# Fused value-weight product moved from set-up into the first pipeline iteration, with reordered start-up loads and a reworked mixing tail for the last block

A Trainium2 kernel in raw Bass, reviewed for correctness before it was run.

## The reference

~~~python
import numpy as np
import jax
import jax.numpy as jnp
def _softmax(x, axis=-1):
    return jax.nn.softmax(x, axis=axis)
def _gelu(x):
    return jax.nn.gelu(x, approximate=True)
def _silu(x):
    return jax.nn.silu(x)
def _sigmoid(x):
    return jax.nn.sigmoid(x)
def _layernorm(x, axis=-1, eps=1e-05):
    m = jnp.mean(x, axis=axis, keepdims=True)
    v = jnp.var(x, axis=axis, keepdims=True)
    return (x - m) / jnp.sqrt(v + eps)
def _scatter_add(tgt, idx, src, axis=0):
    return tgt.at[idx].add(src)
def _segment_sum(src, seg, n):
    return jax.ops.segment_sum(src, seg, n)
kernel_name = 'mk_adj_resnorm_d2_adj_r2_c2de1d'
def setup_inputs(seed: int=0):
    np.random.seed(seed)
    _w = jnp.asarray
    def _rec_inputs():
        import jax
        import jax.numpy as jnp
        _gk = jax.random.key(seed)
        x = 7.22e-05 + 1 * jax.random.normal(jax.random.fold_in(_gk, 1), (128, 64, 512), jnp.float32)
        _a = jax.random.bernoulli(jax.random.fold_in(_gk, 2), 0.0625, (64, 64))
        _a = jnp.logical_or(_a, jnp.swapaxes(_a, -1, -2))
        _a = jnp.logical_or(_a, jnp.eye(64, dtype=bool))
        _af = _a.astype(jnp.float32)
        adj = _af
        return (x, adj)
    x, adj = _rec_inputs()
    def _L0_gnn_setup():
        import jax, jax.numpy as jnp
        import numpy as np
        EPS = 1e-08
        def _row_stochastic_causal(A, causal_mask):
            A = A * causal_mask
            deg = jnp.maximum(A.sum(axis=-1, keepdims=True), EPS)
            return A / deg
        key = jax.random.key(seed)
        k = jax.random.split(key, 5)
        B, N, D = (4, 1024, 512)
        s = 1.0 / np.sqrt(D)
        h = jax.random.normal(k[0], (B, N, D), dtype=jnp.float32)
        W_lang = jax.random.normal(k[1], (D, D), dtype=jnp.float32) * s
        W_grav = jax.random.normal(k[2], (D, D), dtype=jnp.float32) * s
        W_V = jax.random.normal(k[3], (D, D), dtype=jnp.float32) * s
        W_O = jax.random.normal(k[4], (D, D), dtype=jnp.float32) * s
        causal_mask = jnp.tril(jnp.ones((N, N), dtype=jnp.float32))
        gate_logit = jnp.zeros((), jnp.float32)
        log_sigma = jnp.zeros((), jnp.float32)
        return {'h': h, 'causal_mask': causal_mask, 'W_lang': W_lang, 'W_grav': W_grav, 'W_V': W_V, 'W_O': W_O, 'gate_logit': gate_logit, 'log_sigma': log_sigma}
    _L0_gnn_all = _L0_gnn_setup()
    _L0_gnn_in = {k: v for k, v in _L0_gnn_all.items() if k in ('W_lang', 'W_grav', 'W_V', 'W_O', 'gate_logit', 'log_sigma')}
    del _L0_gnn_all
    def _L1_gnn_setup():
        import jax, jax.numpy as jnp
        import numpy as np
        DIM = 199
        K_HOP = 3
        def _khop_support(n, k):
            A = np.eye(n, dtype=np.float64)
            idx = np.arange(n)
            A[idx, (idx + 1) % n] = 1.0
            A[(idx + 1) % n, idx] = 1.0
            S = np.linalg.matrix_power(A, k)
            return (S > 0).astype(np.float32)
        key = jax.random.key(seed)
        kx, kk = jax.random.split(key)
        batch, n, f = (128, DIM, 512)
        x = jax.random.normal(kx, (batch, n, f), dtype=jnp.float32)
        support = jnp.asarray(_khop_support(n, K_HOP))
        limit = float(np.sqrt(6.0 / (n + n)))
        kernel = jax.random.uniform(kk, (n, n), minval=-limit, maxval=limit, dtype=jnp.float32)
        bias = jnp.zeros((f,), dtype=jnp.float32)
        return {'x': x, 'support': support, 'kernel': kernel, 'bias': bias}
    _L1_gnn_all = _L1_gnn_setup()
    _L1_gnn_in = {k: v for k, v in _L1_gnn_all.items() if k in ('bias',)}
    del _L1_gnn_all
    return {'x': x, 'adj': adj, 'L0_gnn_W_lang': _L0_gnn_in['W_lang'], 'L0_gnn_W_grav': _L0_gnn_in['W_grav'], 'L0_gnn_W_V': _L0_gnn_in['W_V'], 'L0_gnn_W_O': _L0_gnn_in['W_O'], 'L0_gnn_gate_logit': _L0_gnn_in['gate_logit'], 'L0_gnn_log_sigma': _L0_gnn_in['log_sigma'], 'L1_gnn_bias': _L1_gnn_in['bias']}
def reference(x, adj, L0_gnn_W_lang, L0_gnn_W_grav, L0_gnn_W_V, L0_gnn_W_O, L0_gnn_gate_logit, L0_gnn_log_sigma, L1_gnn_bias):
    import jax
    import jax.numpy as jnp
    def _L0_gnn_ref(h, causal_mask, W_lang, W_grav, W_V, W_O, gate_logit, log_sigma):
        import jax, jax.numpy as jnp
        import numpy as np
        EPS = 1e-08
        def _row_stochastic_causal(A, causal_mask):
            A = A * causal_mask
            deg = jnp.maximum(A.sum(axis=-1, keepdims=True), EPS)
            return A / deg
        z_l = jnp.einsum('bnd,ed->bne', h, W_lang)
        z_g = jnp.einsum('bnd,ed->bne', h, W_grav)
        v = jnp.einsum('bnd,ed->bne', h, W_V)
        N = h.shape[-2]
        not_eye = 1.0 - jnp.eye(N, dtype=h.dtype)
        zn = z_l / jnp.maximum(jnp.linalg.norm(z_l, axis=-1, keepdims=True), EPS)
        A_l = jnp.maximum(jnp.einsum('bnd,bmd->bnm', zn, zn), 0.0) * not_eye
        sq = jnp.sum(z_g * z_g, axis=-1, keepdims=True)
        d2 = jnp.maximum(sq + jnp.swapaxes(sq, -1, -2) - 2.0 * jnp.einsum('bnd,bmd->bnm', z_g, z_g), 0.0)
        sigma = jnp.exp(log_sigma)
        A_g = jnp.exp(-d2 / (2.0 * sigma * sigma)) * not_eye
        K_l = _row_stochastic_causal(A_l, causal_mask)
        K_g = _row_stochastic_causal(A_g, causal_mask)
        w_l = jax.nn.sigmoid(gate_logit)
        K = w_l * K_l + (1.0 - w_l) * K_g
        out = jnp.einsum('bnm,bmd->bnd', K, v)
        return jnp.einsum('bnd,ed->bne', out, W_O)
    def _L1_gnn_ref(x, support, kernel, bias):
        import jax, jax.numpy as jnp
        import numpy as np
        DIM = 199
        K_HOP = 3
        def _khop_support(n, k):
            A = np.eye(n, dtype=np.float64)
            idx = np.arange(n)
            A[idx, (idx + 1) % n] = 1.0
            A[(idx + 1) % n, idx] = 1.0
            S = np.linalg.matrix_power(A, k)
            return (S > 0).astype(np.float32)
        W = support * kernel
        out = jnp.einsum('bnf,nm->bmf', x, W)
        out = out + bias
        return out
    x = _layernorm(x + _L0_gnn_ref(x, adj, L0_gnn_W_lang, L0_gnn_W_grav, L0_gnn_W_V, L0_gnn_W_O, L0_gnn_gate_logit, L0_gnn_log_sigma), axis=-1)
    x = _layernorm(x + _L1_gnn_ref(x, adj, adj, L1_gnn_bias), axis=-1)
    return x
_drawn_inputs = setup_inputs
def setup_inputs(seed=0):
    import zlib
    import numpy as np
    out = dict(_drawn_inputs(seed))
    spreads = {'L1_gnn_bias': (0.0, 0.1)}
    factors = {}
    for name, (base, spread) in spreads.items():
        noise = np.random.default_rng([zlib.crc32(name.encode()), seed]).standard_normal(out[name].shape)
        drawn = base * np.exp(spread * noise) if base else spread * noise
        out[name] = jnp.asarray(drawn.astype(out[name].dtype))
    for name, factor in factors.items():
        out[name] = (out[name] * factor).astype(out[name].dtype)
    return out
~~~

## The kernel before

This version passed the check below.

Parts that the change does not touch are left out, as marked.

~~~python
from contextlib import ExitStack
import concourse.bass as bass
from concourse import mybir
GRAPHS, NODES, DIM = 128, 64, 512
PART = 128
TOKENS = GRAPHS * NODES
BLOCK = 512
NB = TOKENS // BLOCK
TPB = BLOCK // PART
DC = DIM // PART
TRI = DC * (DC + 1) // 2
FILLS = 2 * DC + TPB
RING = 4
EPS = 1e-8
LN_EPS = 1e-5
(SUM_A, SUM_B, DIAG, SQ, SQ_MAX, GRAV_ROWS, DIAG_R, COS_ROWS, DIAG_LO, DIST, COS, A_LANG, A_GRAV,
 DEG, DEG_MAX, DEG_INV, FACTOR, SCALED, K_A, K_B) = range(1, 21)
ATTN_STEPS = 20
def tri(i, j):
    return (i * DC - i * (i - 1) // 2 + (j - i)) * PART
def build(nc, x, xT, adj, w_lang, w_grav, w_v, w_oT, gate, log_sigma, bias, consts, out):
    fp32, fp32r = mybir.dt.float32, mybir.dt.float32r
    ALU, ACT, AX = mybir.AluOpType, mybir.ActivationFunctionType, mybir.AxisListType
    x_blk = x.rearrange("(s t p) d -> s p t d", t=TPB, p=PART)
    out_blk = out.rearrange("(s t p) d -> s p t d", t=TPB, p=PART)
    with ExitStack() as ctx:
        def sb(name, shape, dt=fp32):
            return ctx.enter_context(nc.sbuf_tensor(name, shape, dt))
        def sem(name):
            return ctx.enter_context(nc.semaphore(name))
# ... lines 31 to 42 left out
        PT = sb("PT", [PART, TPB, 2, PART])
        S = sb("S", [PART, 2, TPB, NODES])
        D = sb("D", [PART, 2, TPB, NODES])
# ... lines 46 to 48 left out
        K = sb("K", [PART, TPB, PART])
# ... lines 50 to 89 left out
        ring = [ctx.enter_context(nc.psum_tensor(f"ring{b}", [PART, BLOCK], fp32))
                for b in range(RING)]
        lowp = ctx.enter_context(nc.psum_tensor("lowp", [PART, TPB, 2, PART], fp32))
        highp = ctx.enter_context(nc.psum_tensor("highp", [PART, TPB, 2, PART], fp32))
# ... lines 94 to 129 left out
        h1_ready = sem("h1_ready")
        h1_lo_ready = sem("h1_lo_ready")
        mix_filled = sem("mix_filled")
        mix_taken = sem("mix_taken")
# ... lines 134 to 137 left out
        SMALL_LOADS = 6
        w_raw = [r, o, h, w_stage]
        w_hi = [UT_hi[:, :, 0, :], UT_hi[:, :, 1, :], y_hi[:, :, :], h1_hi[:, :, :]]
        w_lo = [UT_lo[:, :, 0, :], UT_lo[:, :, 1, :], y_lo[:, :, :], h1_lo[:, :, :]]
        def ge(eng, semaphore, value):
            if not isinstance(value, int) or value > 0:
                eng.wait_ge(semaphore, value)
        def live(s, back):
            return not isinstance(s, int) or 0 <= s - back < NB
        def pipeline(eng, iteration):
            iteration(0, 0)
            iteration(1, 1)
            with eng.Fori(1, NB // 2 - 1) as i:
                iteration(2 * i, 0)
                iteration(2 * i + 1, 1)
            for s in range(NB - 2, NB + 2):
                iteration(s, s % 2)
        def is_last(k):
            return isinstance(k, int) and k == NB - 1
        HALF = TPB // 2
        LAST_H1 = 2 * TPB * (NB - 1)
        block = ctx.enter_context(nc.Block())
        @block.sync
        def _(sp):
            def load_weight(n, w):
                for c in range(DC):
                    sp.dma_start(w_raw[n][:, c, :], w[c * PART:(c + 1) * PART, :])\
                        .then_inc(w_loaded[n * DC + c], 16)
            load_weight(0, w_lang)
            load_weight(1, w_grav)
            load_weight(2, w_v)
            load_weight(3, w_oT)
            sp.dma_start(hT[:, :, :], xT[0]).then_inc(hT_loaded, 16)
            sp.dma_start(cst[:, :], consts).then_inc(small_loaded, 16)
            for g in range(2):
                sp.dma_start(adj2[g * NODES:(g + 1) * NODES, :], adj).then_inc(small_loaded, 16)
            sp.dma_start(bias_b[:, :], bias.to_broadcast([PART, DIM])).then_inc(small_loaded, 16)
            sp.dma_start(scal[:, 0:1], gate.to_broadcast([PART, 1])).then_inc(small_loaded, 16)
            sp.dma_start(scal[:, 1:2], log_sigma.to_broadcast([PART, 1])).then_inc(small_loaded, 16)
            sp.wait_ge(hT_lo_ready, 1)
            sp.dma_start(hT[:, :, :], xT[1]).then_inc(hT_loaded, 16)
            def iteration(s, p):
                if live(s, 2) and is_last(s - 2):
                    for t in range(TPB):
                        if t < TPB - 1:
                            sp.wait_ge(out_ready, TPB * (s - 2) + t + 1)
                        else:
                            sp.wait_ge(out_ready_dve, 1)
                        sp.dma_start(out_blk[s - 2, :, t, :], o_last[:, t, :]).then_inc(out_stored, 16)
                elif live(s, 2):
                    sp.wait_ge(out_ready, TPB * (s - 1))
                    sp.dma_start(out_blk[s - 2], o[:, :, :]).then_inc(out_stored, 16)
                if live(s, -2):
                    sp.wait_ge(hT_lo_ready, s + 2)
                    sp.dma_start(hT[:, :, :], xT[s + 2]).then_inc(hT_loaded, 16)
                if live(s, 0):
                    if isinstance(s, int) and s == 0:
                        sp.wait_ge(w_lo_ready, 3 * DC)
                    else:
                        sp.wait_ge(ky_taken, TPB * s)
                    sp.dma_start(h[:, :, :], x_blk[s]).then_inc(h_loaded, 16)
            pipeline(sp, iteration)
            sp.wait_ge(out_stored, 16 * (NB - 1 + TPB))
        @block.tensor
        def _(pe):
            def three_pass(dst, terms, done, start=True, stop=True):
                last = None
                for n, (a_hi, a_lo, b_hi, b_lo) in enumerate(terms):
# ... lines 206 to 208 left out
                if done is not None:
                    last.then_inc(done, 1)
            fill = 0
            for k in range(DC):
                pe.wait_ge(w_lo_ready, k + 1)
                for i in range(DC):
                    sl = slice(i * PART, (i + 1) * PART)
                    three_pass(ring[i][:, 0:DIM - i * PART],
                               [(UT_hi[:, k, 0, sl], UT_lo[:, k, 0, sl],
                                 UT_hi[:, k, 0, i * PART:], UT_lo[:, k, 0, i * PART:])],
                               proj_filled if k == DC - 1 else None, start=(k == 0), stop=(k == DC - 1))
            fill = DC
            for w in range(1, 2):
                for i in range(DC):
                    ge(pe, proj_lo, fill - RING + 1)
                    terms = []
                    for k in range(DC):
                        sl = slice(i * PART, (i + 1) * PART)
                        terms.append((UT_hi[:, k, w, sl], UT_lo[:, k, w, sl],
                                      UT_hi[:, k, w, i * PART:], UT_lo[:, k, w, i * PART:]))
                    if i == 0:
                        pe.wait_ge(w_lo_ready, DC * (w + 1))
                    three_pass(ring[fill % RING][:, 0:DIM - i * PART], terms, proj_filled)
                    fill += 1
            pe.wait_ge(w_lo_ready, 4 * DC)
            for i in range(DC):
                ge(pe, proj_lo, fill - RING + 1)
                sl = slice(i * PART, (i + 1) * PART)
                three_pass(ring[fill % RING][:, :],
                           [(y_hi[:, k, sl], y_lo[:, k, sl], h1_hi[:, k, :], h1_lo[:, k, :])
                            for k in range(DC)], proj_filled)
                fill += 1
            def project(s, p, w, j):
                n = w * DC + j
                ge(pe, proj_lo, FILLS * (s + 1) + n - RING + 1)
                three_pass(ring[n % RING][:, :],
                           [(U_hi[w][:, tri(i, j):tri(i, j) + PART], U_lo[w][:, tri(i, j):tri(i, j) + PART],
                             hT_hi[p][:, i, :], hT_lo[p][:, i, :]) for i in range(j + 1)], proj_filled)
            def value_tile(s, p, t):
                n = 2 * DC + t
                ge(pe, proj_lo, FILLS * (s + 1) + n - RING + 1)
                sl = slice(t * PART, (t + 1) * PART)
                three_pass(ring[n % RING][:, :],
                           [(hT_hi[p][:, c, sl], hT_lo[p][:, c, sl], MT_hi[:, c, :], MT_lo[:, c, :])
                            for c in range(DC)], proj_filled)
            def gram_tile(s, p, t):
                sl = slice(t * PART, (t + 1) * PART)
                terms = [(hT_hi[p][:, j, sl], hT_lo[p][:, j, sl], UT_hi[:, j, :, sl], UT_lo[:, j, :, sl])
                         for j in range(DC)]
                if t == 0:
                    pe.wait_ge(proj_lo, FILLS * (s + 1) + 2 * DC - 1)
                three_pass(lowp[:, t, :, :], terms[:-1], None, stop=False)
                if t == 0:
                    pe.wait_ge(proj_lo, FILLS * (s + 1) + 2 * DC)
                three_pass(lowp[:, t, :, :], terms[-1:], gram_filled if t == TPB - 1 else None, start=False)
            def attend_tile(k, t):
                if t == 0:
                    pe.wait_ge(kt_lo_ready, k + 1)
                if t >= 2:
                    pe.wait_ge(ky_taken, TPB * k + t - 1)
                three_pass(high2[:, t % 2, :],
                           [(KT_hi[:, t, :], KT_lo[:, t, :], y_hi[:, t, :], y_lo[:, t, :])], ky_filled)
            def mix_tile(k, t):
                if is_last(k):
                    pe.matmul(mix_bank[t], ones[:, :], bias_hi[:, :], start=True, stop=False)
                    pe.matmul(mix_bank[t], ones[:, :], bias_lo[:, :], start=False, stop=False)
                if is_last(k) and t < TPB - 1:
                    pe.wait_ge(h1_lo_dve, t + 1)
                elif is_last(k):
                    pe.wait_ge(h1_lo_ready, TPB * k + 1)
                else:
                    pe.wait_ge(h1_lo_ready, TPB * k + t + 1)
                three_pass(mix_bank[t],
                           [(W1_hi[:, :], W1_lo[:, :], h1_hi[:, t, :], h1_lo[:, t, :])], mix_filled,
                           start=not is_last(k))
            def iteration(s, p):
                cur, prev = live(s, 0), live(s, 1)
                if cur:
                    pe.wait_ge(hT_lo_ready, s + 1)
# ... lines 288 to 291 left out
                    project(s, p, 1, 2)
                if prev:
                    pe.wait_ge(attn_step, ATTN_STEPS * (s - 1) + K_B)
                    ge(pe, mix_taken, TPB * (s - 1))
                    for t in range(TPB):
                        last = pe.transpose(KTp[:, t, :], K[:, t, :], ident)
                    last.then_inc(kt_filled, 1)
                if cur:
                    project(s, p, 1, 3)
                if prev:
                    attend_tile(s - 1, 0)
                    attend_tile(s - 1, 1)
                if cur:
                    gram_tile(s, p, 0)
                if prev:
                    attend_tile(s - 1, 2)
                if cur:
                    gram_tile(s, p, 1)
                if prev:
                    attend_tile(s - 1, 3)
                if cur:
                    gram_tile(s, p, 2)
                    gram_tile(s, p, 3)
                    value_tile(s, p, 0)
                    pe.wait_ge(gram_taken, s + 1)
                    ge(pe, ky_taken, TPB * s)
                    for t in range(TPB):
                        for w in range(2):
                            last = pe.transpose(highp[:, t, w, :], PT[:, t, w, :], ident)
                    last.then_inc(pt_filled, 1)
                    value_tile(s, p, 1)
                if prev:
                    mix_tile(s - 1, 0)
                    mix_tile(s - 1, 1)
                if cur:
                    value_tile(s, p, 2)
                    pe.wait_ge(attn_step, ATTN_STEPS * s + SUM_B)
                if prev:
                    mix_tile(s - 1, 2)
                    mix_tile(s - 1, 3)
                if cur and not is_last(s):
                    value_tile(s, p, 3)
                if cur:
                    ge(pe, mix_taken, TPB * (s - 1) + 1)
                    pe.wait_ge(attn_step, ATTN_STEPS * s + DIAG_LO)
                    pe.matmul(bcast, same_r[:, :], D_hi[:, :, :, :], start=True, stop=False)
                    pe.matmul(bcast, same_r[:, :], D_lo[:, :, :, :], start=False, stop=True)\
                        .then_inc(bcast_filled, 1)
                if is_last(s):
                    value_tile(s, p, 3)
            pe.wait_ge(small_loaded, 16 * SMALL_LOADS)
            pe.wait_ge(dve_setup, 8)
            pipeline(pe, iteration)
        @block.scalar
        def _(act):
            def split_weight(n):
                for c in range(DC):
                    act.wait_ge(w_loaded[n * DC + c], 16)
                    act.activation(w_hi[n][:, c, :], w_raw[n][:, c, :], ACT.Copy).then_inc(w_hi_ready, 1)
            def split_hT(k, p):
                act.wait_ge(hT_loaded, 16 * (k + 1))
                act.activation(hT_hi[p][:, :, :], hT[:, :, :], ACT.Copy).then_inc(hT_hi_ready, 1)
            split_weight(0)
            split_weight(1)
            split_weight(2)
            fill = 0
            for w in range(2):
                if w == 1:
                    split_weight(3)
                    split_hT(0, 0)
                for i in range(DC):
                    act.wait_ge(proj_filled, fill + 1)
                    act.activation(U_hi[w][:, tri(i, i):tri(i, i) + PART], ring[fill % RING][:, 0:PART],
                                   ACT.Copy, scale=0.5).then_inc(act_setup, 1)
                    if i < DC - 1:
                        act.activation(U_hi[w][:, tri(i, i) + PART:tri(i, i) + (DC - i) * PART],
                                       ring[fill % RING][:, PART:DIM - i * PART], ACT.Copy)\
                            .then_inc(act_setup, 1)
                    fill += 1
            for i in range(DC):
                act.wait_ge(proj_filled, fill + 1)
                act.activation(MT_hi[:, i, :], ring[fill % RING][:, :], ACT.Copy).then_inc(act_setup, 1)
                fill += 1
                if i == 0:
                    act.wait_ge(small_loaded, 16 * SMALL_LOADS)
                    act.activation(wtmp[:, 0:1], scal[:, 0:1], ACT.Exp, scale=-1.0).then_inc(exps_ready, 1)
                    act.activation(wtmp[:, 1:2], scal[:, 1:2], ACT.Exp, scale=-2.0).then_inc(exps_ready, 1)
            def take_hi(s, n, dst):
                act.wait_ge(proj_filled, FILLS * (s + 1) + n + 1)
                act.activation(dst, ring[n % RING][:, :], ACT.Copy).then_inc(proj_hi, 1)
            def norm_tile(n, t, dst, src, done):
                act.activation(dst, src, ACT.Identity, bias=shift[n][:, t:t + 1],
                               scale=rstd[n][:, t:t + 1]).then_inc(done, 1)
            def iteration(s, p):
                cur, prev, prev2 = live(s, 0), live(s, 1), live(s, 2)
                def h1_hi_tile(t):
                    norm_tile(0, t, h1_hi[:, t, :], r[:, t, :], h1_ready)
                def h1_tile(t):
                    if prev and not is_last(s - 1):
                        if t == 0:
                            act.wait_ge(ln_step[0], 4 * s)
                        h1_hi_tile(t)
                        norm_tile(0, t, r[:, t, :], r[:, t, :], h1_ready)
                def take_u(n):
                    if cur:
                        take_hi(s, n, UT_hi[:, n % DC, n // DC, :])
                def take_y(t):
                    if cur:
                        take_hi(s, 2 * DC + t, y_hi[:, t, :])
                def out_tile(t):
                    if prev2 and is_last(s - 2):
                        if t % HALF == 0:
                            act.wait_ge(ln_step[1], 4 * (s - 2) + 4 * (t // HALF + 1))
                        if t < TPB - 1:
                            norm_tile(1, t, o_last[:, t, :], mix_bank[t], out_ready)
                    elif prev2:
                        if t == 0:
                            act.wait_ge(ln_step[1], 4 * (s - 1))
                        norm_tile(1, t, o[:, t, :], o[:, t, :], out_ready)
                take_u(0)
                take_u(1)
                take_u(2)
                if not is_last(s - 1):
                    out_tile(0)
                    out_tile(1)
                take_u(3)
                take_u(DC)
                if live(s, -1):
                    split_hT(s + 1, 1 - p)
                take_u(DC + 1)
                take_u(DC + 2)
                if prev:
                    act.wait_ge(kt_filled, s)
                    act.activation(KT_hi[:, :, :], KTp, ACT.Copy).then_inc(kt_hi_ready, 1)
                if is_last(s - 1):
                    out_tile(0)
                    out_tile(1)
                out_tile(2)
                out_tile(3)
                take_u(DC + 3)
                if cur:
                    act.wait_ge(gram_filled, s + 1)
                    act.activation(PT[:, :, :, :], lowp[:, :, :, :], ACT.Copy).then_inc(gram_taken, 1)
                h1_tile(0)
                h1_tile(1)
                take_y(0)
                h1_tile(2)
                h1_tile(3)
                if prev and is_last(s - 1):
                    for half in range(2):
                        a, b = half * HALF, half * HALF + 1
                        act.wait_ge(ln_step[0], 4 * (s - 1) + 4 * (half + 1))
                        h1_hi_tile(a)
                        h1_hi_tile(b)
                        norm_tile(0, b, r[:, b, :], r[:, b, :], h1_ready)
                take_y(1)
                if not is_last(s):
                    take_y(2)
                if cur:
                    act.wait_ge(attn_step, ATTN_STEPS * s + DIAG_R)
                    act.activation(D_hi[:, :, :, :], D[:, :, :, :], ACT.Copy).then_inc(diag_hi_ready, 1)
                if is_last(s):
                    take_y(2)
                else:
                    take_y(3)
                if cur:
                    act.wait_ge(attn_step, ATTN_STEPS * s + DIST)
                    act.activation(S[:, 1, :, :], S[:, 1, :, :], ACT.Exp, scale=neg_c[:, 0:1])\
                        .then_inc(exp_ready, 1)
                if is_last(s):
                    take_y(3)
            act.wait_ge(dve_setup, 9)
            pipeline(act, iteration)
        @block.vector
        def _(dve):
            def split_weight(n):
                for c in range(DC):
                    dve.wait_ge(w_hi_ready, n * DC + c + 1)
                    dve.tensor_tensor(w_lo[n][:, c, :], w_raw[n][:, c, :], w_hi[n][:, c, :].bitcast(fp32),
                                      ALU.subtract).then_inc(w_lo_ready, 1)
            split_weight(0)
            split_weight(1)
            split_weight(2)
            def small_constants():
                dve.wait_ge(small_loaded, 16 * SMALL_LOADS)
                dve.wait_ge(pool_setup, 3)
                dve.tensor_tensor(mask[:, :], adj2[:, :], eye, ALU.mult).then_inc(dve_setup, 1)
                dve.wait_ge(dve_setup, 1)
                dve.tensor_tensor(mask[:, :], adj2[:, :], mask[:, :], ALU.subtract).then_inc(dve_setup, 1)
                dve.tensor_tensor(adj2[:, :], adj2[:, :], adj2[:, :], ALU.mult).then_inc(dve_setup, 1)
                dve.wait_ge(dve_setup, 3)
                dve.tensor_copy(same_r[:, :], same)
                dve.tensor_scalar(ones[:, :], same[0:1, :], 0.0, 1.0, ALU.mult, ALU.add)
                dve.tensor_copy(bias_hi[:, :], bias_b[0:1, :]).then_inc(dve_setup, 1)
                for g in range(2):
                    rows = slice(g * NODES, (g + 1) * NODES)
                    dve.tensor_tensor(W1[rows, rows], adj2[rows, :], cst[rows, 2 * PART:2 * PART + NODES],
                                      ALU.add).then_inc(dve_setup, 1)
                dve.wait_ge(dve_setup, 6)
                dve.tensor_tensor(bias_lo[:, :], bias_b[0:1, :], bias_hi[:, :].bitcast(fp32), ALU.subtract)
                dve.tensor_copy(W1_hi[:, :], W1[:, :]).then_inc(dve_setup, 1)
                dve.wait_ge(dve_setup, 7)
                dve.tensor_tensor(W1_lo[:, :], W1[:, :], W1_hi[:, :].bitcast(fp32), ALU.subtract)\
                    .then_inc(dve_setup, 1)
                dve.wait_ge(exps_ready, 2)
                dve.tensor_scalar(neg_c[:, :], wtmp[:, 1:2], -0.5, None, ALU.mult).then_inc(dve_setup, 1)
                dve.tensor_scalar(wtmp[:, 2:3], wtmp[:, 0:1], 1.0, None, ALU.add).then_inc(dve_setup, 1)
                dve.wait_ge(dve_setup, 10)
                dve.reciprocal(wtmp[:, 3:4], wtmp[:, 2:3]).then_inc(dve_setup, 1)
                dve.wait_ge(dve_setup, 11)
                dve.tensor_copy(gain[:, 0, :], wtmp[:, 3:4].to_broadcast([PART, TPB])).then_inc(dve_setup, 1)
                dve.wait_ge(dve_setup, 12)
                dve.tensor_scalar(gain[:, 1, :], gain[:, 0, :], -1.0, 1.0, ALU.mult, ALU.add)\
                    .then_inc(dve_setup, 1)
            fill, taken = 0, 0
            for w in range(2):
                if w == 1:
                    split_weight(3)
                for i in range(DC):
                    taken += 1 + (i < DC - 1)
                    dve.wait_ge(act_setup, taken)
                    diag = slice(tri(i, i), tri(i, i) + PART)
                    last = dve.scalar_tensor_tensor(U_lo[w][:, diag], ring[fill % RING][:, 0:PART], 0.5,
                                                    U_hi[w][:, diag].bitcast(fp32), ALU.mult, ALU.subtract)
                    if i < DC - 1:
                        rest = slice(tri(i, i) + PART, tri(i, i) + (DC - i) * PART)
                        last = dve.tensor_tensor(U_lo[w][:, rest], ring[fill % RING][:, PART:DIM - i * PART],
                                                 U_hi[w][:, rest].bitcast(fp32), ALU.subtract)
                    last.then_inc(proj_lo, 1)
                    fill += 1
            for i in range(DC):
                taken += 1
                dve.wait_ge(act_setup, taken)
                dve.tensor_tensor(MT_lo[:, i, :], ring[fill % RING][:, :], MT_hi[:, i, :].bitcast(fp32),
                                  ALU.subtract).then_inc(proj_lo, 1)
                fill += 1
                if i == 0:
                    small_constants()
            def take_lo(s, n, dst, hi):
                dve.wait_ge(proj_hi, FILLS * s + n + 1)
                dve.tensor_tensor(dst, ring[n % RING][:, :], hi.bitcast(fp32), ALU.subtract)\
                    .then_inc(proj_lo, 1)
            eye_b = eye.unsqueeze(1).to_broadcast([PART, 2 * TPB, NODES])
            eye_t = eye.unsqueeze(1).to_broadcast([PART, TPB, NODES])
            mask_t = mask[:, :].unsqueeze(1).to_broadcast([PART, TPB, NODES])
            def over_cols(v):
                return v.unsqueeze(2).to_broadcast([PART, v.shape[1], NODES])
            S_all = S[:, :, :, :].rearrange("p w t n -> p (w t) n")
            D_all = D[:, :, :, :].rearrange("p w t n -> p (w t) n")
# ... lines 541 to 543 left out
            def iteration(s, p):
                cur, prev, prev2 = live(s, 0), live(s, 1), live(s, 2)
                def attn(k, step):
                    dve.wait_ge(attn_step, ATTN_STEPS * k + step)
# ... lines 548 to 558 left out
                def residual(t):
                    if prev:
# ... lines 561 to 563 left out
                        dve.tensor_tensor(r[:, t, :], high2[:, t % 2, :], h[:, t, :], ALU.add)\
                            .then_inc(ky_taken, 1)
                def residual_statistics(t):
                    if prev:
                        dve.wait_ge(ky_taken, TPB * (s - 1) + t + 1)
                        statistics(0, t, r[:, t, :])
                def add_bias(t):
# ... lines 571 to 612 left out
                def last_h1():
                    def full(t):
                        dve.wait_ge(ln_step[0], 4 * (s - 1) + 4 * (t // HALF + 1))
                        dve.tensor_scalar(h1_full[:, t, :], r[:, t, :], rstd[0][:, t:t + 1],
                                          shift[0][:, t:t + 1], ALU.mult, ALU.add).then_inc(h1_full_dve, 1)
                    def rest(t, src, full_ready, full_count, hi_count):
                        dve.wait_ge(full_ready, full_count)
                        dve.wait_ge(h1_ready, hi_count)
                        dve.tensor_tensor(h1_lo[:, t, :], src[:, t, :], h1_hi[:, t, :].bitcast(fp32),
                                          ALU.subtract).then_inc(h1_lo_dve, 1)
                    full(0)
                    rest(0, h1_full, h1_full_dve, 1, LAST_H1 + 1)
                    rest(1, r, h1_ready, LAST_H1 + 3, LAST_H1 + 3)
                    full(2)
                    rest(2, h1_full, h1_full_dve, 2, LAST_H1 + 4)
                if prev2 and is_last(s - 2):
                    t = TPB - 1
                    dve.wait_ge(ln_step[1], 4 * (s - 2) + 8)
                    dve.tensor_scalar(o_last[:, t, :], mix_bank[t], rstd[1][:, t:t + 1], shift[1][:, t:t + 1],
                                      ALU.mult, ALU.add).then_inc(out_ready_dve, 1)
                elif prev2 and not is_last(s - 1):
                    dve.wait_ge(stat[1], 2 * TPB * (s - 2) + TPB)
                take_u(0)
                if prev2 and not is_last(s - 2) and not is_last(s - 1):
                    aggregate(1)
                take_u(1)
                take_u(2)
                if prev and not is_last(s - 1):
                    attention_weights(s - 1, True)
                else:
                    take_u(3)
                take_u(DC)
                take_u(DC + 1)
                take_u(DC + 2)
                if prev:
                    dve.wait_ge(kt_hi_ready, s)
                    dve.tensor_tensor(KT_lo[:, :, :], KTp, KT_hi[:, :, :].bitcast(fp32), ALU.subtract)\
                        .then_inc(kt_lo_ready, 1)
                if is_last(s - 1):
                    for t in range(1, TPB):
                        dve.wait_ge(mix_taken, TPB * (s - 2) + t + 1)
                        statistics(1, t, o[:, t, :])
                    dve.wait_ge(stat[1], 2 * TPB * (s - 2) + TPB)
                    dve.memset(anchor[:, :], 0.0)
                    aggregate(1)
                take_u(DC + 3)
                if prev and is_last(s - 1):
                    def residual_and_statistics(t):
                        residual(t)
                        residual_statistics(t)
                    halves(0, 2 * TPB * (s - 1), residual_and_statistics)
                    last_h1()
                elif prev:
                    residual(0)
                    residual(1)
                    residual_statistics(0)
# ... lines 669 to 677 left out
                if cur:
                    dve.wait_ge(pt_filled, s + 1)
                    for g in range(2):
                        rows = slice(g * NODES, (g + 1) * NODES)
                        dve.tensor_tensor(S[rows, :, :, :].rearrange("p w t n -> p t w n"),
                                          highp[rows, :, :, rows], PT[rows, :, :, rows], ALU.add)\
# ... lines 684 to 700 left out
                def diagonals_rest():
                    dve.wait_ge(diag_hi_ready, s + 1)
                    dve.tensor_tensor(D_lo[:, :, :, :], D[:, :, :, :], D_hi[:, :, :, :].bitcast(fp32),
                                      ALU.subtract).then_inc(attn_step, 1)
                def scale_columns():
                    dve.wait_ge(bcast_filled, s + 1)
# ... lines 707 to 747 left out
        def _(pool):
            pool.memset(W1[:, :], 0.0).then_inc(pool_setup, 1)
            pool.memset(K[:, :, :], 0.0).then_inc(pool_setup, 1)
            pool.memset(minus_half[:, :], -0.5).then_inc(pool_setup, 1)
            pool.memset(minus_one[:, :], -1.0).then_inc(pool_setup, 1)
            pool.memset(ln_eps[:, :], LN_EPS).then_inc(pool_setup, 1)
            pool.wait_ge(pool_setup, 5)
            def split_hT(k, p):
                pool.wait_ge(hT_hi_ready, k + 1)
                pool.tensor_tensor(hT_lo[p][:, :, :], hT[:, :, :], hT_hi[p][:, :, :].bitcast(fp32),
                                   ALU.subtract).then_inc(hT_lo_ready, 1)
            def norm_factors(n, k, tiles=range(TPB), part=0):
                sl = slice(tiles[0], tiles[-1] + 1)
                step = 4 * k + 4 * part
                pool.wait_ge(stat[n], 2 * TPB * k + 2 * len(tiles) * (part + 1))
                pool.tensor_tensor(var_e[n][:, sl], mv[n][:, sl, 1], ln_eps[:, sl], ALU.add)\
                    .then_inc(ln_step[n], 1)
                pool.tensor_tensor(neg_m[n][:, sl], mv[n][:, sl, 0], minus_one[:, sl], ALU.mult)\
                    .then_inc(ln_step[n], 1)
                pool.wait_ge(ln_step[n], step + 2)
                pool.tensor_tensor(rstd[n][:, sl], var_e[n][:, sl], minus_half[:, sl], ALU.pow)\
                    .then_inc(ln_step[n], 1)
                pool.wait_ge(ln_step[n], step + 3)
                pool.tensor_tensor(shift[n][:, sl], neg_m[n][:, sl], rstd[n][:, sl], ALU.mult)\
                    .then_inc(ln_step[n], 1)
            def norm_halves(n, k):
                for half in range(2):
                    norm_factors(n, k, range(half * HALF, (half + 1) * HALF), half)
            def iteration(s, p):
                cur, prev, prev2 = live(s, 0), live(s, 1), live(s, 2)
                def h1_rest(t):
                    if prev and is_last(s - 1):
                        if t == TPB - 1:
                            pool.wait_ge(h1_ready, LAST_H1 + 6)
                            pool.tensor_tensor(h1_lo[:, t, :], r[:, t, :], h1_hi[:, t, :].bitcast(fp32),
                                               ALU.subtract).then_inc(h1_lo_ready, 1)
                    elif prev:
                        pool.wait_ge(h1_ready, 2 * (TPB * (s - 1) + t + 1))
                        pool.tensor_tensor(h1_lo[:, t, :], r[:, t, :], h1_hi[:, t, :].bitcast(fp32),
                                           ALU.subtract).then_inc(h1_lo_ready, 1)
                if prev2 and is_last(s - 2):
                    norm_halves(1, s - 2)
                elif prev2:
                    norm_factors(1, s - 2)
                if live(s, -1):
                    split_hT(s + 1, 1 - p)
                if prev and is_last(s - 1):
                    norm_halves(0, s - 1)
                elif prev:
                    norm_factors(0, s - 1)
                for t in range(TPB):
                    h1_rest(t)
                if cur:
                    pool.wait_ge(attn_step, ATTN_STEPS * s + SQ_MAX)
                    pool.tensor_tensor(rn[:, :], rq[:, :], minus_half[:, :], ALU.pow)\
                        .then_inc(rnorm_ready, 1)
            split_hT(0, 0)
            pipeline(pool, iteration)
def kernel(x, adj, L0_gnn_W_lang, L0_gnn_W_grav, L0_gnn_W_V, L0_gnn_W_O, L0_gnn_gate_logit,
           L0_gnn_log_sigma, L1_gnn_bias):
# ... lines 808 to 830 left out
    aps = {n: nc.dram_tensor(n, a.shape, mybir.dt.from_np(a.dtype), kind="ExternalInput").ap()
           for n, a in arrays.items()}
    aps["out"] = nc.dram_tensor("out", (TOKENS, DIM), mybir.dt.float32, kind="ExternalOutput").ap()
# ... lines 834 to 837 left out
~~~

## The change

The change shortens both ends of the pipeline. At the start, the transposed first block is loaded and split before the output weight, and the four fills that form the combined value matrix `MT` move behind the first block's eight projections, so the tensor engine begins block 0 earlier. `fills_before` renumbers the ring fills for that order. At the end, the bias matmuls of the last block are issued ahead of its mix tiles, and the vector engine takes over the last low part of `h1` from Pool.

~~~diff
--- before.py
+++ after.py
@@ -151,8 +151,11 @@
                 iteration(2 * i, 0)
                 iteration(2 * i + 1, 1)
             for s in range(NB - 2, NB + 2):
                 iteration(s, s % 2)
+        def fills_before(s, n):
+            late = DC if isinstance(s, int) and s == 0 and n < 2 * DC else 0
+            return FILLS * (s + 1) + n - late
         def is_last(k):
             return isinstance(k, int) and k == NB - 1
         HALF = TPB // 2
         LAST_H1 = 2 * TPB * (NB - 1)
@@ -165,10 +168,10 @@
                         .then_inc(w_loaded[n * DC + c], 16)
             load_weight(0, w_lang)
             load_weight(1, w_grav)
             load_weight(2, w_v)
+            sp.dma_start(hT[:, :, :], xT[0]).then_inc(hT_loaded, 16)
             load_weight(3, w_oT)
-            sp.dma_start(hT[:, :, :], xT[0]).then_inc(hT_loaded, 16)
             sp.dma_start(cst[:, :], consts).then_inc(small_loaded, 16)
             for g in range(2):
                 sp.dma_start(adj2[g * NODES:(g + 1) * NODES, :], adj).then_inc(small_loaded, 16)
             sp.dma_start(bias_b[:, :], bias.to_broadcast([PART, DIM])).then_inc(small_loaded, 16)
@@ -229,25 +232,25 @@
                     if i == 0:
                         pe.wait_ge(w_lo_ready, DC * (w + 1))
                     three_pass(ring[fill % RING][:, 0:DIM - i * PART], terms, proj_filled)
                     fill += 1
-            pe.wait_ge(w_lo_ready, 4 * DC)
-            for i in range(DC):
-                ge(pe, proj_lo, fill - RING + 1)
-                sl = slice(i * PART, (i + 1) * PART)
-                three_pass(ring[fill % RING][:, :],
-                           [(y_hi[:, k, sl], y_lo[:, k, sl], h1_hi[:, k, :], h1_lo[:, k, :])
-                            for k in range(DC)], proj_filled)
-                fill += 1
+            def value_weights():
+                pe.wait_ge(w_lo_ready, 4 * DC)
+                for i in range(DC):
+                    pe.wait_ge(proj_lo, 4 * DC + i - RING + 1)
+                    sl = slice(i * PART, (i + 1) * PART)
+                    three_pass(ring[i % RING][:, :],
+                               [(y_hi[:, k, sl], y_lo[:, k, sl], h1_hi[:, k, :], h1_lo[:, k, :])
+                                for k in range(DC)], proj_filled)
             def project(s, p, w, j):
                 n = w * DC + j
-                ge(pe, proj_lo, FILLS * (s + 1) + n - RING + 1)
+                ge(pe, proj_lo, fills_before(s, n) - RING + 1)
                 three_pass(ring[n % RING][:, :],
                            [(U_hi[w][:, tri(i, j):tri(i, j) + PART], U_lo[w][:, tri(i, j):tri(i, j) + PART],
                              hT_hi[p][:, i, :], hT_lo[p][:, i, :]) for i in range(j + 1)], proj_filled)
             def value_tile(s, p, t):
                 n = 2 * DC + t
-                ge(pe, proj_lo, FILLS * (s + 1) + n - RING + 1)
+                ge(pe, proj_lo, fills_before(s, n) - RING + 1)
                 sl = slice(t * PART, (t + 1) * PART)
                 three_pass(ring[n % RING][:, :],
                            [(hT_hi[p][:, c, sl], hT_lo[p][:, c, sl], MT_hi[:, c, :], MT_lo[:, c, :])
                             for c in range(DC)], proj_filled)
@@ -255,12 +258,12 @@
                 sl = slice(t * PART, (t + 1) * PART)
                 terms = [(hT_hi[p][:, j, sl], hT_lo[p][:, j, sl], UT_hi[:, j, :, sl], UT_lo[:, j, :, sl])
                          for j in range(DC)]
                 if t == 0:
-                    pe.wait_ge(proj_lo, FILLS * (s + 1) + 2 * DC - 1)
+                    pe.wait_ge(proj_lo, fills_before(s, 2 * DC - 1))
                 three_pass(lowp[:, t, :, :], terms[:-1], None, stop=False)
                 if t == 0:
-                    pe.wait_ge(proj_lo, FILLS * (s + 1) + 2 * DC)
+                    pe.wait_ge(proj_lo, fills_before(s, 2 * DC - 1) + 1)
                 three_pass(lowp[:, t, :, :], terms[-1:], gram_filled if t == TPB - 1 else None, start=False)
             def attend_tile(k, t):
                 if t == 0:
                     pe.wait_ge(kt_lo_ready, k + 1)
@@ -269,14 +272,9 @@
                 three_pass(high2[:, t % 2, :],
                            [(KT_hi[:, t, :], KT_lo[:, t, :], y_hi[:, t, :], y_lo[:, t, :])], ky_filled)
             def mix_tile(k, t):
                 if is_last(k):
-                    pe.matmul(mix_bank[t], ones[:, :], bias_hi[:, :], start=True, stop=False)
-                    pe.matmul(mix_bank[t], ones[:, :], bias_lo[:, :], start=False, stop=False)
-                if is_last(k) and t < TPB - 1:
                     pe.wait_ge(h1_lo_dve, t + 1)
-                elif is_last(k):
-                    pe.wait_ge(h1_lo_ready, TPB * k + 1)
                 else:
                     pe.wait_ge(h1_lo_ready, TPB * k + t + 1)
                 three_pass(mix_bank[t],
                            [(W1_hi[:, :], W1_lo[:, :], h1_hi[:, t, :], h1_lo[:, t, :])], mix_filled,
@@ -297,8 +295,12 @@
                         last = pe.transpose(KTp[:, t, :], K[:, t, :], ident)
                     last.then_inc(kt_filled, 1)
                 if cur:
                     project(s, p, 1, 3)
+                if isinstance(s, int) and s == 0:
+                    value_weights()
+                    pe.wait_ge(small_loaded, 16 * SMALL_LOADS)
+                    pe.wait_ge(dve_setup, 8)
                 if prev:
                     attend_tile(s - 1, 0)
                     attend_tile(s - 1, 1)
                 if cur:
@@ -319,8 +321,14 @@
                         for w in range(2):
                             last = pe.transpose(highp[:, t, w, :], PT[:, t, w, :], ident)
                     last.then_inc(pt_filled, 1)
                     value_tile(s, p, 1)
+                if prev and is_last(s - 1):
+                    for t in range(TPB):
+                        if t >= 2:
+                            pe.wait_ge(ky_taken, TPB * (s - 1) + t + 1)
+                        pe.matmul(mix_bank[t], ones[:, :], bias_hi[:, :], start=True, stop=False)
+                        pe.matmul(mix_bank[t], ones[:, :], bias_lo[:, :], start=False, stop=False)
                 if prev:
                     mix_tile(s - 1, 0)
                     mix_tile(s - 1, 1)
                 if cur:
@@ -338,10 +346,8 @@
                     pe.matmul(bcast, same_r[:, :], D_lo[:, :, :, :], start=False, stop=True)\
                         .then_inc(bcast_filled, 1)
                 if is_last(s):
                     value_tile(s, p, 3)
-            pe.wait_ge(small_loaded, 16 * SMALL_LOADS)
-            pe.wait_ge(dve_setup, 8)
             pipeline(pe, iteration)
         @block.scalar
         def _(act):
             def split_weight(n):
@@ -356,10 +362,10 @@
             split_weight(2)
             fill = 0
             for w in range(2):
                 if w == 1:
+                    split_hT(0, 0)
                     split_weight(3)
-                    split_hT(0, 0)
                 for i in range(DC):
                     act.wait_ge(proj_filled, fill + 1)
                     act.activation(U_hi[w][:, tri(i, i):tri(i, i) + PART], ring[fill % RING][:, 0:PART],
                                    ACT.Copy, scale=0.5).then_inc(act_setup, 1)
@@ -367,18 +373,13 @@
                         act.activation(U_hi[w][:, tri(i, i) + PART:tri(i, i) + (DC - i) * PART],
                                        ring[fill % RING][:, PART:DIM - i * PART], ACT.Copy)\
                             .then_inc(act_setup, 1)
                     fill += 1
-            for i in range(DC):
-                act.wait_ge(proj_filled, fill + 1)
-                act.activation(MT_hi[:, i, :], ring[fill % RING][:, :], ACT.Copy).then_inc(act_setup, 1)
-                fill += 1
-                if i == 0:
-                    act.wait_ge(small_loaded, 16 * SMALL_LOADS)
-                    act.activation(wtmp[:, 0:1], scal[:, 0:1], ACT.Exp, scale=-1.0).then_inc(exps_ready, 1)
-                    act.activation(wtmp[:, 1:2], scal[:, 1:2], ACT.Exp, scale=-2.0).then_inc(exps_ready, 1)
+            act.wait_ge(small_loaded, 16 * SMALL_LOADS)
+            act.activation(wtmp[:, 0:1], scal[:, 0:1], ACT.Exp, scale=-1.0).then_inc(exps_ready, 1)
+            act.activation(wtmp[:, 1:2], scal[:, 1:2], ACT.Exp, scale=-2.0).then_inc(exps_ready, 1)
             def take_hi(s, n, dst):
-                act.wait_ge(proj_filled, FILLS * (s + 1) + n + 1)
+                act.wait_ge(proj_filled, fills_before(s, n) + 1)
                 act.activation(dst, ring[n % RING][:, :], ACT.Copy).then_inc(proj_hi, 1)
             def norm_tile(n, t, dst, src, done):
                 act.activation(dst, src, ACT.Identity, bias=shift[n][:, t:t + 1],
                                scale=rstd[n][:, t:t + 1]).then_inc(done, 1)
@@ -428,8 +429,12 @@
                     out_tile(1)
                 out_tile(2)
                 out_tile(3)
                 take_u(DC + 3)
+                if isinstance(s, int) and s == 0:
+                    for i in range(DC):
+                        act.wait_ge(proj_filled, 4 * DC + i + 1)
+                        act.activation(MT_hi[:, i, :], ring[i % RING][:, :], ACT.Copy).then_inc(act_setup, 1)
                 if cur:
                     act.wait_ge(gram_filled, s + 1)
                     act.activation(PT[:, :, :, :], lowp[:, :, :, :], ACT.Copy).then_inc(gram_taken, 1)
                 h1_tile(0)
@@ -518,16 +523,10 @@
                         last = dve.tensor_tensor(U_lo[w][:, rest], ring[fill % RING][:, PART:DIM - i * PART],
                                                  U_hi[w][:, rest].bitcast(fp32), ALU.subtract)
                     last.then_inc(proj_lo, 1)
                     fill += 1
-            for i in range(DC):
-                taken += 1
-                dve.wait_ge(act_setup, taken)
-                dve.tensor_tensor(MT_lo[:, i, :], ring[fill % RING][:, :], MT_hi[:, i, :].bitcast(fp32),
-                                  ALU.subtract).then_inc(proj_lo, 1)
-                fill += 1
-                if i == 0:
-                    small_constants()
+            small_constants()
+            setup_taken = taken
             def take_lo(s, n, dst, hi):
                 dve.wait_ge(proj_hi, FILLS * s + n + 1)
                 dve.tensor_tensor(dst, ring[n % RING][:, :], hi.bitcast(fp32), ALU.subtract)\
                     .then_inc(proj_lo, 1)
@@ -624,8 +623,9 @@
                     rest(0, h1_full, h1_full_dve, 1, LAST_H1 + 1)
                     rest(1, r, h1_ready, LAST_H1 + 3, LAST_H1 + 3)
                     full(2)
                     rest(2, h1_full, h1_full_dve, 2, LAST_H1 + 4)
+                    rest(3, r, h1_ready, LAST_H1 + 6, LAST_H1 + 6)
                 if prev2 and is_last(s - 2):
                     t = TPB - 1
                     dve.wait_ge(ln_step[1], 4 * (s - 2) + 8)
                     dve.tensor_scalar(o_last[:, t, :], mix_bank[t], rstd[1][:, t:t + 1], shift[1][:, t:t + 1],
@@ -655,8 +655,13 @@
                     dve.wait_ge(stat[1], 2 * TPB * (s - 2) + TPB)
                     dve.memset(anchor[:, :], 0.0)
                     aggregate(1)
                 take_u(DC + 3)
+                if isinstance(s, int) and s == 0:
+                    for i in range(DC):
+                        dve.wait_ge(act_setup, setup_taken + i + 1)
+                        dve.tensor_tensor(MT_lo[:, i, :], ring[i % RING][:, :],
+                                          MT_hi[:, i, :].bitcast(fp32), ALU.subtract).then_inc(proj_lo, 1)
                 if prev and is_last(s - 1):
                     def residual_and_statistics(t):
                         residual(t)
                         residual_statistics(t)
@@ -775,14 +780,9 @@
                     norm_factors(n, k, range(half * HALF, (half + 1) * HALF), half)
             def iteration(s, p):
                 cur, prev, prev2 = live(s, 0), live(s, 1), live(s, 2)
                 def h1_rest(t):
-                    if prev and is_last(s - 1):
-                        if t == TPB - 1:
-                            pool.wait_ge(h1_ready, LAST_H1 + 6)
-                            pool.tensor_tensor(h1_lo[:, t, :], r[:, t, :], h1_hi[:, t, :].bitcast(fp32),
-                                               ALU.subtract).then_inc(h1_lo_ready, 1)
-                    elif prev:
+                    if prev and not is_last(s - 1):
                         pool.wait_ge(h1_ready, 2 * (TPB * (s - 1) + t + 1))
                         pool.tensor_tensor(h1_lo[:, t, :], r[:, t, :], h1_hi[:, t, :].bitcast(fp32),
                                            ALU.subtract).then_inc(h1_lo_ready, 1)
                 if prev2 and is_last(s - 2):
~~~

## The check

The check is the build for the chip, then a run in the instruction-level simulator with its race detector on. The run must end, and the outputs must be finite and agree with the reference within bounds. The ways it can end:

A. it passes
B. a data race: two accesses to the same memory (SBUF, PSUM or DRAM) that nothing orders, a PSUM bank conflict among them
C. a semaphore race: a wait that different increments can meet, or an increment or clear that is not ordered with a wait and can change what the wait sees
D. deadlock or hang: instructions wait on each other for ever, whether the build finds the cycle, the simulator stops, or the run times out
E. NaN or inf turns up in an output or on the way
F. wrong values: finite, but they differ from the reference by more than the check allows
G. a read of memory that was never written or still holds another tile's data, or an access out of bounds
H. the build refuses the kernel: no space, an operand or instruction that the hardware rules do not allow, or a check of the builder such as low-precision accumulation
I. the chip stops the program with an error

## The review, before the run

**Ring numbering.** Set-up now makes fills 0–7. Block 0 projections are 8–15, `value_weights` 16–19, and value tiles 20–23. `fills_before(0, n)` gives 8+n for n<8 and 12+n otherwise, which matches. Because 8 and 16 are multiples of `RING`, `ring[n % RING]` and `ring[i % RING]` name the right banks. From s=1 the old formula holds, and `proj_lo` totals 8+8+4+4=24 after block 0. ACT waits for `4 * DC + i + 1` = 17+i. DVE waits for `setup_taken + i + 1` with `setup_taken` = 14. Both are right.

**Ring reuse.** `value_weights` waits for `proj_lo` ≥ 13+i, so fill 12+i has been taken. Value tile 0 waits for 17, so fill 16 has left `ring[0]`. This is safe.

**U operands.** Projection n=0 waits for `proj_lo` ≥ 5, and the lang factors need 4. Projection n=4 waits for 9, and the grav factors need 8. This is safe.

**MT operands.** This is the place that deserves the least trust. `value_tile` reads `MT_hi[:, c, :]` and `MT_lo[:, c, :]` for every c in 0..3. Its only wait is `ge(pe, proj_lo, fills_before(s, n) - RING + 1)`. For s=0, t=0 this is 12+8−4+1 = 17.

Count 17 covers only `MT_lo[:, 0, :]`. Chunks 1, 2 and 3 are signalled by counts 18, 19 and 20.

Between `value_weights()` and that tile, PE waits only for `small_loaded`, `dve_setup` ≥ 8 and, in `gram_tile`, `proj_lo` ≥ 15 and 16. `dve_setup` comes from `small_constants()`, which runs before the MT work. The `prev` blocks do not run at s=0. `gram_taken` is waited for only after value tile 0. So the ACT writes of `MT_hi[:, 1:4]` and the DVE writes of `MT_lo[:, 1:4]` have no edge to these PE reads. Tiles 1 and 2 wait for 18 and 19, which is still short of 20 for `MT_lo`.

In the old order MT was fills 8–11, and projection n=3 already waited for 12, so the ring wait covered the operand by accident. The move removed that cover. A wait for `proj_lo` ≥ 20 before value tile 0 is missing.

In time, four gram tiles (presumably 48 matmuls) probably give ACT and DVE enough slack, so values may come out right. A detector that follows semaphore order would still report the race.

**Weight staging.** `y_hi` and `h1_hi` hold the split weights until `value_weights`. `take_y(0)` writes `y_hi` only after `proj_filled` ≥ 21, behind fills 16–19 in PE order. `w_lo_ready` ≥ 16 covers the splits. SP reloads `h` after `w_lo_ready` ≥ 12.

**Start-up deadlock.** `small_constants` needs `exps_ready`, which ACT raises after its eight set-up fills without needing PE block 0. ACT then waits for `dve_setup` ≥ 9, which DVE reaches. ACT and DVE both handle MT after `take_u(DC + 3)`, matching PE order. No cycle was found. The moved `small_loaded` and `dve_setup` waits still precede the first use of `ident`, `same_r`, `W1` and `ones`.

**Last block bias.** At s=16, `attend_tile(15, 0)` has waited for `kt_lo_ready`, so KTp has been read. `mix_bank[0]` and `[1]` appear to lie in `lowp`, since normal trips fill them before the `SUM_B` wait. Banks 2 and 3 appear to be the two `high2` banks, and waits for `ky_taken` 63 and 64 cover residuals 2 and 3. The mapping is not shown. Mix tiles accumulate with `start=False`, and no other start is visible in those banks in between.

**Last h1 tile.** `LAST_H1` = 120, and ACT adds six. `rest(3, …)` waits for 126, and `h1_lo_dve` reaches 4 for `mix_tile`'s `t + 1`. Pool's old write and the PE wait on it are both gone. The earlier PE reads of `h1_lo` are ordered through `ky_filled`.

**Numerics and shapes.** The same products and splits are computed, with no new shapes or dtypes.

Chances: A 15%, B 76%, C 3%, D 2%, E 0.5%, F 1.5%, G 1%, H 0.5%, I 0.5%.

Forecast: B.

## The result

The version failed with a data race.

~~~text
RaceCondition: Single-core race (core 0)
READ(MT_hi) without proper synchronization with prior op WRITE(MT_hi) which is Activation instruction #44, but this READ is only synchronized with Activation instructions through #43.
Prior Instruction I-1858 : ACT Activation wait:S[proj_filled]>=18 out=[dt.float32r@MT_hi_set+512:[[2048, 128], [1, 512]]] in=[dt.float32@ring1_set:[[512, 128], [1, 512]], 0, 1, 0] func=ActivationFunctionType.Copy  update:S[act_setup]++1
Current Instruction I-450 :  PE Matmult out=[dt.float32@ring0_set:[[512, 128], [1, 512]]] in=[dt.float32r@MT_hi_set+512:[[2048, 128], [1, 512]], dt.float32r@hT_hi0_set+512:[[2048, 128], [1, 128]]] start_tensor_calc=False stop_tensor_calc=False tile_size=(128, 128) tile_position=(0, 0) 
~~~

## The repair

A later version passed the same check. Against the failing version:

~~~diff
--- before.py
+++ after.py
@@ -242,18 +242,20 @@
                                [(y_hi[:, k, sl], y_lo[:, k, sl], h1_hi[:, k, :], h1_lo[:, k, :])
                                 for k in range(DC)], proj_filled)
             def project(s, p, w, j):
                 n = w * DC + j
                 ge(pe, proj_lo, fills_before(s, n) - RING + 1)
                 three_pass(ring[n % RING][:, :],
                            [(U_hi[w][:, tri(i, j):tri(i, j) + PART], U_lo[w][:, tri(i, j):tri(i, j) + PART],
                              hT_hi[p][:, i, :], hT_lo[p][:, i, :]) for i in range(j + 1)], proj_filled)
             def value_tile(s, p, t):
+                if isinstance(s, int) and s == 0 and t == 0:
+                    pe.wait_ge(proj_lo, 5 * DC)
                 n = 2 * DC + t
                 ge(pe, proj_lo, fills_before(s, n) - RING + 1)
                 sl = slice(t * PART, (t + 1) * PART)
                 three_pass(ring[n % RING][:, :],
                            [(hT_hi[p][:, c, sl], hT_lo[p][:, c, sl], MT_hi[:, c, :], MT_lo[:, c, :])
                             for c in range(DC)], proj_filled)
             def gram_tile(s, p, t):
                 sl = slice(t * PART, (t + 1) * PART)
                 terms = [(hT_hi[p][:, j, sl], hT_lo[p][:, j, sl], UT_hi[:, j, :, sl], UT_lo[:, j, :, sl])
~~~

## Why

The fault is a missing order between the writers of `MT_hi` and `MT_lo` and the first value tile of block 0. The only wait inside `value_tile` is `ge(pe, proj_lo, fills_before(s, n) - RING + 1)`. That line protects the ring bank that the tile writes. It was not set for the operand `MT_hi[:, c, :]`, which the tile reads for every c from 0 to 3, and it covers chunk 0 alone.

**The counts.** `RING` is 4, `DC` is 4 and `FILLS` is 12. `proj_lo` rises once per fill that the vector engine has taken.

- Set-up gives counts 1 to 8.
- The eight projections of block 0 give 9 to 16.
- The four MT fills give 17 to 20.

For s = 0, t = 0, n is 8 and the wait is 12 + 8 − 4 + 1 = 17. Count 17 means that `MT_lo[:, 0, :]` is written. Before that write the vector engine waited for `setup_taken + i + 1`, so `MT_hi[:, 0, :]` is ordered as well. Chunks 1, 2 and 3 stand behind counts 18, 19 and 20, for which nothing before the tile waits. The first of the gram tiles between waits for 15 and 16, which are projections. `dve_setup` comes from `small_constants()`, ahead of the MT work.

**The message.** The writer waits for `S[proj_filled]>=18`. That is `4 * DC + i + 1` with i = 1, reading `ring1`. The reader takes `MT_hi_set+512` and `hT_hi0_set+512` over 128 columns and writes `ring0`. That is chunk c = 1 of value tile 0, since 8 % 4 is 0.

The numbers #43 and #44 also come out. The activations before the MT copies are:

- 12 for the first three weight splits;
- 7 for the first factor;
- 1 for the block split and 4 for the fourth weight;
- 7 for the second factor and 2 exponentials, which makes 33 in set-up;
- 8 `take_u` copies and one `split_hT` in iteration 0, which makes 42.

Counted from one, #43 is MT chunk 0 and #44 is chunk 1. The read is ordered exactly through chunk 0.

**Why the earlier version was safe.** There the wait of value tile 0 was also 17, but MT was fills 8 to 11, complete at count 12. Projection n = 3 already waited for 12 + 3 − 4 + 1 = 12. The change kept the threshold and moved MT to the counts up to 20.

**The repair.** Two lines are added: `if isinstance(s, int) and s == 0 and t == 0:` and `pe.wait_ge(proj_lo, 5 * DC)`. The value 20 is reached only after the fourth MT subtraction. The vector engine alone raises `proj_lo` here, in program order, and it waited for each `act_setup` count before subtracting. One wait therefore covers all four chunks of both tensors. Later tiles and blocks follow on the same tensor engine. It is a cure, because it adds the missing edge and silences nothing.

The repair touches nothing else. The reordered loads, the early bias matmuls and the moved last `h1` part stay as they were and passed, so they did not cause this failure.

The tool named one pair only. That chunks 2 and 3 of `MT_hi` and chunks 1 to 3 of `MT_lo` had the same gap follows from the counts and was not reported. Whether any value was wrong is not shown.

## On a chip

The fault could do harm on a chip: if the scalar or vector engine is late, the tensor engine multiplies block 0 by old contents of `MT_hi` or `MT_lo` and gives wrong values, with nothing in the kernel to flag them. This rests on the code and on the Trainium skill's "Trainium Architecture — The Big Picture", by which engines run independently and meet only through semaphores. The four gram tiles in between may usually leave enough time, but no chip run is shown.

## The review in hindsight

The review was right in both letter and place. The deciding step was to treat the ring wait as a wait for a bank and then ask what it proves about the operand: "Count 17 covers only `MT_lo[:, 0, :]`. Chunks 1, 2 and 3 are signalled by counts 18, 19 and 20." It then listed every other wait on the tensor engine between `value_weights()` and the tile and found none that reached 20.

It also explained why the same tile had been safe before: projection n = 3 already waited for 12. It named the wait that the repair later added, `proj_lo` ≥ 20 before value tile 0. The tool's chunk, offset 512, is the first one that the review called unordered.

Its remark that gram tiles "probably give ACT and DVE enough slack" is a guess about time that no run settles, and it was marked as such. No real flaw shows.

## What to carry to other kernels

When work is moved within a pipeline, list every operand it produces and find, for each consumer, the wait that proves every part of it written. A wait for a free ring slot takes its number from an older fill of that slot, not from the operands; it may cover an operand under one order of fills and lose it under another, even where its number stays the same. Write out the count at which each chunk becomes ready and compare it with the consumer's threshold. Where the threshold is smaller, look for another wait that orders the chunk, and add one if there is none. Before relying on a single wait for the last chunk's count, check that one engine alone raises that count, in order, or that the count is the total of all the increments, and that every other writer of the operand is itself ordered before one of the counted increments.
